# A change to a kernel

A Trainium2 kernel in Tile for eight cores. Each change is traced through the code before it is run; then its result is given, and at the end why.

## The inputs

From the reference program:

~~~python
kernel_name = 'mk_prb_d1_jaxref_r8_e028c8'
~~~

The reference program's inputs, by name, type and shape, before any split over the cores:

~~~text
L0_attn_x: bfloat16 [2, 1024, 128]
L0_attn_W: bfloat16 [128, 256]
L0_attn_b: bfloat16 [256]
L0_attn_gamma: bfloat16 [128]
L0_attn_beta: bfloat16 [128]
L0_ffn_g1: bfloat16 [128]
L0_ffn_g2: bfloat16 [128]
L0_ffn_w_down: bfloat16 [128, 64]
L0_ffn_wq: bfloat16 [64, 64]
L0_ffn_wk: bfloat16 [64, 64]
L0_ffn_wv: bfloat16 [64, 64]
L0_ffn_w_up: bfloat16 [64, 128]
L0_ffn_router_w: bfloat16 [128, 8]
L0_ffn_w1: bfloat16 [8, 128, 256]
L0_ffn_w2: bfloat16 [8, 256, 128]
L0_ffn_w3: bfloat16 [8, 128, 256]
~~~

## The kernel

This version passes the check below.

~~~python
import math
import numpy as np
import ml_dtypes
import concourse.bass as bass
from concourse import mybir
from concourse.replica_groups import get_dma_mask_from_physical
from concourse.libnrt import PhysicalAddress, logical_to_physical_core_id
DT = mybir.dt
ALU = mybir.AluOpType
ACTF = mybir.ActivationFunctionType
AX = mybir.AxisListType
F32, F32R, BF, FH = DT.float32, DT.float32r, DT.bfloat16, DT.float16
S, D, L, H, E, FF = 1024, 128, 64, 16, 8, 256
OFF = 68.0
NS = 32
BIG = 3.0e38
def input_shard_spec():
    return {"L0_attn_x": ("core_a", None, None)}
def _consts():
    bf = ml_dtypes.bfloat16
    p = np.arange(128)
    c0 = (1.0 + 1e-5) ** -0.5
    cen = (np.eye(128) - 1.0 / 128) * c0
    rowmask = (p[:, None] // 16 == np.arange(8)[None, :]).astype(np.float32)
    sel = np.zeros((128, 128), np.float32)
    for h in range(16):
        for e in range(2):
            for d in range(4):
                sel[4 * h + d, 8 * h + 4 * e + d] = 1
    pos = np.arange(S, dtype=np.float32)
    inv = (1.0 / np.float32(10000.0) ** (np.arange(0, 4, 2, dtype=np.float32) / np.float32(4))).astype(np.float32)
    ang = (pos[:, None] * inv[None, :]).astype(np.float32).astype(np.float64)
    co, si = np.cos(ang), np.sin(ang)
    tab = np.stack([co[:, 0], co[:, 0], co[:, 1], co[:, 1], -si[:, 0], si[:, 0], -si[:, 1], si[:, 1]], -1)
    tabk = tab.reshape(8, 128, 8).transpose(1, 0, 2).reshape(128, 64)
    f32c = np.concatenate([cen, rowmask, tabk, np.eye(128)], 1).astype(np.float32)
    hfc = np.eye(128).astype(np.float16).view(bf)
    bfc = np.concatenate([np.eye(128).astype(bf), sel.astype(bf), hfc], 1)
    jf, jb = [], []
    k = np.arange(128)
    i32 = np.arange(32)
    for j in range(4):
        own = tab.reshape(256, 4, 8)[:, j].reshape(2, 128, 8).transpose(1, 0, 2).reshape(128, 16) * 0.5
        m01 = np.where(k[:, None] <= 4 * i32[None, :] + j, BIG, 0.0)
        jf.append(np.concatenate([own, m01], 1))
        smask = np.where(np.arange(512)[None, :] <= 4 * p[:, None] + j, 0.0, -1e30)
        jb.append(smask)
    return f32c, bfc, np.stack(jf).astype(np.float32), np.stack(jb).astype(bf)
def kernel(tc, ins, outs):
    nc = tc.nc
    Pool, PE, DVE, ACT = mybir.EngineType.Pool, mybir.EngineType.PE, mybir.EngineType.DVE, mybir.EngineType.Activation
    V, A, G, T, Y = nc.vector, nc.scalar, nc.gpsimd, nc.tensor, nc.sync
    f32c_n, bfc_n, jf_n, jb_n = _consts()
    f32c_d = nc.inline_tensor(f32c_n, name="c_f32")
    bfc_d = nc.inline_tensor(bfc_n, name="c_bf")
    jf_d = nc.inline_tensor(jf_n, name="c_jf")
    jb_d = nc.inline_tensor(jb_n, name="c_jb")
    x = ins["L0_attn_x"]
    out = outs[0]
    g = lambda n: ins["L0_ffn_" + n]
    a_ = lambda n: ins["L0_attn_" + n]
    with tc.sbuf_pool(name="sb", bufs=1) as sb, tc.sbuf_pool(name="pp", bufs=5) as pp, \
            tc.psum_pool(name="ps", bufs=2) as ps:
        def st(shape, dt=F32, name=None):
            return sb.tile(shape, dt, name=name)
        def psS(dt=F32):
            return ps.tile([128, 1024 if dt == F32 else 2048], dt, name="psS" + str(dt), tag="S")
        def psM(dt=F32):
            return ps.tile([128, 512 if dt == F32 else 1024], dt, name="psM" + str(dt), tag="M")
        every = st([128, 2, 2, 4, 128], BF, "every")
        mine = [st([128, 128], BF, "mine%d" % u) for u in range(2)]
        xt = st([128, 8, 128], BF, "xt")
        xo = st([128, 2, 128], BF, "xo")
        fc = st([128, 328], F32, "fc")
        bc = st([128, 384], BF, "bc")
        jf = st([128, 48], F32, "jf")
        jb = st([128, 512], BF, "jb")
        wd = st([128, 64], BF, "wd")
        g1 = st([128, 1], BF, "g1")
        g2 = st([128, 1], BF, "g2")
        wraw = st([64, 3, 64], BF, "wraw")
        gw = st([128, 256], BF, "gw")
        bcol = st([128, 2], BF, "bcol")
        gam = st([128, 128], BF, "gam")
        bet = st([128, 128], BF, "bet")
        wup = st([64, 128], BF, "wup")
        rw = st([128, 8], BF, "rw")
        w1 = st([128, E, FF], BF, "w1")
        w3 = st([128, E, FF], BF, "w3")
        w2 = st([128, E, 2, 128], BF, "w2")
        xv = x[0].rearrange("(c p) d -> p c d", p=128)
        pid_g = G.partition_id()
        j_g = pid_g % 4
        G.dma_start(out=xo[:], in_=x[0].rearrange("(c p j) d -> p c j d", p=128, j=4)[:, :, bass.ds(j_g, 1), :].rearrange("p c o d -> p c (o d)"))
        G.dma_start(out=jf[:], in_=jf_d[bass.ds(j_g, 1)].rearrange("o p f -> p (o f)"))
        G.dma_start(out=jb[:], in_=jb_d[bass.ds(j_g, 1)].rearrange("o p f -> p (o f)"))
        warm = st([128, 512], BF, "warm")
        onesf = st([128, 1], F32, "onesf")
        dmy = st([128, 1], F32, "dmy")
        V.memset(onesf[:], 1.0)
        A.activation(dmy[:], onesf[:], ACTF.Exp)
        Y.dma_start(out=wd[:], in_=g("w_down")[:, :])
        Y.dma_start(out=g1[:], in_=g("g1").rearrange("(p o) -> p o", o=1))
        Y.dma_start(out=xt[:, 0:4, :], in_=xv[:, 0:4, :])
        Y.dma_start(out=fc[:], in_=f32c_d[:, :])
        for n, w in ((0, "wk"), (1, "wq")):
            Y.dma_start(out=wraw[:, n, :], in_=g(w)[:, :])
        A.dma_start(out=bc[:], in_=bfc_d[:, :])
        A.dma_start(out=wraw[:, 2, :], in_=g("wv")[:, :])
        A.dma_start(out=xt[:, 4:8, :], in_=xv[:, 4:8, :])
        j_v = V.partition_id() % 4
        cen = fc[:, 0:128]
        rmask = fc[:, 128:136]
        tabk = fc[:, 136:200].rearrange("p (c f) -> p c f", c=8)
        idf = fc[:, 200:328]
        hc = bc[:, 256:384].bitcast(FH)
        idb = bc[:, 0:128]
        sel = bc[0:64, 128:256]
        tabq = jf[:, 0:16].rearrange("p (c f) -> p c f", c=2)
        m01 = jf[:, 16:48]
        vaug = st([128, 8, 16, 36], F32R, "vaug")
        kslot = st([128, 8, 16, 16], FH, "kslot")
        qslot = st([128, 2, 16, 16], FH, "qslot")
        mhalf = st([128, 10, 1], F32, "mhalf")
        def rsq(o_, i_, eps):
            n = i_.free_size()
            V.tensor_scalar(out=o_, in0=i_, scalar1=eps, scalar2=None, op0=ALU.add)
            G.tensor_tensor(out=o_, in0=o_, in1=mhalf[:, 0:n, :] if len(o_.shape) == 3 else mhalf[:, 0:n, 0], op=ALU.pow)
        st6 = st([128, 10, 6], F32, "st6")
        mv = st([128, 10, 2], F32, "mv")
        r2 = st([128, 10, 1], F32, "r2")
        rr = st([128, 10, 1], F32, "rr")
        xT = st([128, 10, 128], BF, "xT")
        src = lambda c: xo[:, c, :] if c < 2 else xt[:, c - 2, :]
        def stats(c0, c1):
            for c in range(c0, c1):
                V.bn_stats(out=st6[:, c, :], in_=src(c))
                V.bn_aggr(out=mv[:, c, :], in_=st6[:, c, :])
        def x_transpose(c0, c1, eng):
            pt = psM(BF)
            for c in range(c0, c1):
                T.transpose(pt[:, (c - c0) * 128:(c - c0 + 1) * 128], src(c), idb)
            o_, i_ = xT[:, c0:c1, :], pt[:, 0:128 * (c1 - c0)].rearrange("p (c t) -> p c t", t=128)
            (A.copy(o_, i_) if eng is A else V.tensor_copy(o_, i_))
        wdf = st([128, 64], F32, "wdf")
        wcat = st([64, 5, 64], BF, "wcat")
        g1f = st([128, 1], F32, "g1f")
        wdh = st([64, 128], FH, "wdh")
        wdl = st([64, 128], FH, "wdl")
        whi = st([128, 5, 64], FH, "whi")
        wlo = st([128, 5, 64], FH, "wlo")
        def rope_mul(psk, pss, tb, n, nm):
            kA = st([128, n, 16, 4], F32, nm + "A")
            kB = st([128, n, 16, 4], F32, nm + "B")
            bcst = lambda ap: ap.unsqueeze(2).to_broadcast([128, n, 16, 4])
            V.tensor_tensor(out=kA[:], in0=psk, in1=bcst(tb[:, :, 0:4]), op=ALU.mult)
            V.tensor_tensor(out=kB[:], in0=pss, in1=bcst(tb[:, :, 4:8]), op=ALU.mult)
            return kA, kB
        def rope_add(ab):
            V.tensor_tensor(out=ab[0][:], in0=ab[0][:], in1=ab[1][:], op=ALU.add)
            return ab[0]
        tk = st([128, 8, 8], F32, "tk")
        tq = st([128, 2, 8], F32, "tq")
        KT = st([128, 2, 1024], FH, "KT")
        def kv_mm(c0, c1, alloc):
            pk = alloc()
            n = c1 - c0
            pkv = pk[:, 0:256 * n].rearrange("p (c f) -> p c f", c=n)
            for c in range(c0, c1):
                o_ = pkv[:, c - c0, 0:192].rearrange("p (s f) -> p s f", s=3)
                T.matmul(o_, lhsT=xT[:, 2 + c, :], rhs=whi[:, 0::2, :], start=True, stop=False)
                T.matmul(o_, lhsT=xT[:, 2 + c, :], rhs=wlo[:, 0::2, :], start=False, stop=True)
            return pkv[:, :, 0:192].rearrange("p c (s h d) -> p c s h d", s=3, h=16)
        def k_mul(pkv, c0, c1):
            n = c1 - c0
            V.tensor_tensor(out=tk[:, c0:c1], in0=tabk[:, c0:c1], in1=r2[:, 2 + c0:2 + c1].to_broadcast([128, n, 8]), op=ALU.mult)
            return rope_mul(pkv[:, :, 0], pkv[:, :, 1], tk[:, c0:c1, :], n, "k%d" % c0), c0, c1
        def k_hi(kk):
            ab, c0, c1 = kk
            n = c1 - c0
            rk = rope_add(ab)
            ks_ = kslot[:, c0:c1].rearrange("p c h s -> p (c h) s")
            rk_ = rk[:].rearrange("p c h d -> p (c h) d")
            A.copy(ks_[:, :, 0:8].rearrange("p x (t d) -> p x t d", t=2), rk_.unsqueeze(2).to_broadcast([128, n * 16, 2, 4]))
            return ks_, rk_
        def k_lo(kk):
            ks_, rk_ = kk
            V.tensor_tensor(out=ks_[:, :, 8:12], in0=rk_, in1=ks_[:, :, 0:4], op=ALU.subtract)
        def k_trans(c0, c1):
            n = c1 - c0
            pt = psM(FH)
            for gg in range(2):
                for u in range(n):
                    T.transpose(pt[:, (gg * n + u) * 128:(gg * n + u + 1) * 128],
                                kslot[:, c0 + u, 8 * gg:8 * gg + 8, :].rearrange("p h s -> p (h s)"), hc)
            A.copy(KT[:, :, c0 * 128:c1 * 128], pt[:, 0:256 * n].rearrange("p (a t) -> p a t", a=2))
        def v_part(pkv, c0, c1):
            n = c1 - c0
            rv = st([128, n, 16, 4], F32, "rv%d" % c0)
            V.tensor_tensor(out=rv[:], in0=pkv[:, :, 2], in1=r2[:, 2 + c0:2 + c1, :].unsqueeze(3).to_broadcast([128, n, 16, 4]), op=ALU.mult)
            va = vaug[:, c0:c1].rearrange("p c h e -> p (c h) e")
            rv_ = rv[:].rearrange("p c h d -> p (c h) d")
            G.tensor_copy(va[:, :, 0:4], rv_)
            G.tensor_tensor(out=va[:, :, 4:8], in0=rv_, in1=va[:, :, 0:4].bitcast(F32), op=ALU.subtract)
        def q_mm(u):
            pq = psM()
            o_ = pq[:, 0:128].rearrange("p (s f) -> p s f", s=2)
            T.matmul(o_, lhsT=xT[:, u, :], rhs=whi[:, 1:4:2, :], start=True, stop=False)
            T.matmul(o_, lhsT=xT[:, u, :], rhs=wlo[:, 1:4:2, :], start=False, stop=True)
            return pq[:, 0:128].rearrange("p (c s h d) -> p c s h d", c=1, s=2, h=16)
        def q_hi(pqv, u):
            V.tensor_tensor(out=tq[:, u:u + 1], in0=tabq[:, u:u + 1], in1=r2[:, u:u + 1].to_broadcast([128, 1, 8]), op=ALU.mult)
            rq = rope_add(rope_mul(pqv[:, :, 0], pqv[:, :, 1], tq[:, u:u + 1], 1, "q%d" % u))
            qs_ = qslot[:, u]
            rq_ = rq[:, 0]
            A.copy(qs_.rearrange("p x (t d) -> p x t d", d=4)[:, :, 0:3:2, :], rq_.unsqueeze(2).to_broadcast([128, 16, 2, 4]))
            return qs_, rq_
        def q_lo(qq):
            qs_, rq_ = qq
            V.tensor_tensor(out=qs_[:, :, 4:8], in0=rq_, in1=qs_[:, :, 0:4], op=ALU.subtract)
        qT = st([128, 2, 2, 128], FH, "qT")
        def q_trans(u, evac=True):
            pts = []
            for gg in range(2):
                if gg == 0 or not evac:
                    pt = psM(FH)
                o_ = pt[:, gg * 128:(gg + 1) * 128]
                T.transpose(o_, qslot[:, u, 8 * gg:8 * gg + 8, :].rearrange("p h s -> p (h s)"), hc)
                pts.append(o_)
            if evac:
                A.copy(qT[:, u].rearrange("p a b -> p (a b)"), pt[:, 0:256])
            return pts
        qx = st([128, 2, 16, 128], FH, "qx")
        def q_expand(u, src_, heads, eng):
            for h in heads:
                if eng is V:
                    V.tensor_scalar(out=qx[:, u, h, :], in0=src_(h // 8), scalar1=rmask[:, h % 8:h % 8 + 1], scalar2=None, op0=ALU.mult)
                else:
                    A.activation(qx[:, u, h, :], src_(h // 8), ACTF.Copy, scale=rmask[:, h % 8:h % 8 + 1])
        ksd = st([128, 2, 8, NS], FH, "ksd")
        mxs = st([128, 2, 16], F32, "mxs")
        def sample_mm(u):
            p1 = psM()
            for gg in range(2):
                o_ = p1[:, gg * 8 * NS:(gg + 1) * 8 * NS]
                T.matmul(o_, lhsT=qT[:, u, gg, :], rhs=ksd[:, gg].rearrange("p h k -> p (h k)"), start=True, stop=(u == 1))
                if u == 0:
                    T.matmul(o_.rearrange("p (h k) -> p h k", h=8), lhsT=idb,
                             rhs=jb[:, 0:NS].unsqueeze(1).to_broadcast([128, 8, NS]), start=False, stop=True)
            return p1
        def sample_max(u, p1):
            V.tensor_reduce(out=mxs[:, u, :], in_=p1[:, 0:16 * NS].rearrange("p (h k) -> p h k", h=16), axis=AX.X, op=ALU.max)
            V.tensor_scalar(out=qslot[:, u, :, 12:13], in0=mxs[:, u, :].unsqueeze(2), scalar1=-1.0, scalar2=-OFF, op0=ALU.mult, op1=ALU.add)
        xn = st([128, 8, 128], BF, "xn")
        xnT = st([128, 1024], BF, "xnT")
        xno = st([128, 2, 128], F32, "xno")
        bh = st([128, 3], F32, "bh")
        th = st([128, 1024], F32, "th")
        gv = st([128, 1024], F32, "gv")
        tkk = st([128, 1024], F32, "tkk")
        ga = st([128, 1024], F32, "ga")
        gb = st([128, 1024], F32, "gb")
        hs = st([128, 1024], F32, "hs")
        ho = st([128, 256], F32, "ho")
        base = st([128, 2, 128], F32, "base")
        yy = st([128, 2, 128], F32, "yy")
        mvy = st([128, 2, 2], F32, "mvy")
        sty = st([128, 2, 6], F32, "sty")
        ry = st([128, 2, 1], F32, "ry")
        wup8 = st([128, 128], F32, "wup8")
        g2s = st([128, 1], F32, "g2s")
        wr = st([128, 8], F32, "wr")
        def fill():
            qe = lambda gg: qT[:, 0, gg, :]
            pk4 = kv_mm(4, 6, psM)
            k4 = k_hi(k_mul(pk4, 4, 6))
            yield
            v_part(pk4, 4, 6)
            k_lo(k4)
            k_trans(4, 6)
            pk6 = kv_mm(6, 8, psM)
            k6 = k_hi(k_mul(pk6, 6, 8))
            yield
            v_part(pk6, 6, 8)
            k_lo(k6)
            k_trans(6, 8)
            pq0 = q_mm(0)
            q0 = q_hi(pq0, 0)
            yield
            q_lo(q0)
            q_trans(0)
            xn_(0, 8)
            yield
            p1 = sample_mm(0)
            pt0 = psM(BF)
            for c in range(4):
                T.transpose(pt0[:, c * 128:(c + 1) * 128], xn[:, c, :], idb)
            yield
            sample_max(0, p1)
            V.tensor_copy(xnT[:, 0:512], pt0[:, 0:512])
            pt1 = psM(BF)
            for c in range(4):
                T.transpose(pt1[:, c * 128:(c + 1) * 128], xn[:, 4 + c, :], idb)
            yield
            V.tensor_copy(xnT[:, 512:1024], pt1[:, 0:512])
            q_trans(0)
            yield
            for k in range(2):
                sl_ = slice(k * 512, (k + 1) * 512)
                ph = psM()
                T.matmul(ph[:], lhsT=gw[:, 0:128], rhs=xnT[:, sl_], start=True, stop=True)
                A.activation(th[:, sl_], ph[:], ACTF.Tanh, scale=0.5, bias=bh[:, 0:1])
                G.tensor_scalar(out=th[:, sl_], in0=th[:, sl_], scalar1=0.5, scalar2=0.5, op0=ALU.mult, op1=ALU.add)
                q_expand(0, qe, range(8 * k, 8 * k + 4), V)
                yield
                pk_ = psM()
                T.matmul(pk_[:], lhsT=gw[:, 128:256], rhs=xnT[:, sl_], start=True, stop=True)
                A.activation(tkk[:, sl_], pk_[:], ACTF.Tanh, scale=0.5, bias=bh[:, 1:2])
                G.tensor_scalar(out=ga[:, sl_], in0=tkk[:, sl_], scalar1=-0.5, scalar2=0.5, op0=ALU.mult, op1=ALU.add)
                q_expand(0, qe, range(8 * k + 4, 8 * k + 8), V)
                yield
                V.scalar_tensor_tensor(out=gv[:, sl_], in0=ph[:], scalar=bh[:, 2:3], in1=th[:, sl_], op0=ALU.add, op1=ALU.max)
                yield
                for q in range(2):
                    sq = slice(k * 512 + q * 256, k * 512 + q * 256 + 256)
                    V.scalar_tensor_tensor(out=gb[:, sq], in0=ga[:, sq], scalar=-1.0, in1=gv[:, sq], op0=ALU.add, op1=ALU.mult)
                    V.tensor_tensor_scan(out=hs[:, sq], data0=ga[:, sq], data1=gb[:, sq],
                                         initial=0.0 if k + q == 0 else hs[:, sq.start - 1:sq.start], op0=ALU.mult, op1=ALU.add)
                    yield
            pt = psM()
            T.matmul(pt[:, 0:128], lhsT=sel, rhs=wup[:], start=True, stop=True)
            V.tensor_copy(wup8[:], pt[:, 0:128])
            V.tensor_copy(ho[:].unsqueeze(2), hs[:].rearrange("p (i j) -> p i j", j=4)[:, :, bass.ds(j_v, 1)])
            for c in range(2):
                V.tensor_scalar(out=xno[:, c, :], in0=xo[:, c, :], scalar1=mv[:, c, 0:1], scalar2=rr[:, c, :], op0=ALU.subtract, op1=ALU.mult)
            pt = psM()
            for u in range(2):
                T.transpose(pt[:, u * 128:(u + 1) * 128], ho[:, u * 128:(u + 1) * 128], idf)
            yield
            V.tensor_tensor(out=yy[:], in0=xno[:], in1=pt[:, 0:256].rearrange("p (u d) -> p u d", u=2), op=ALU.subtract)
            for u in range(2):
                V.bn_stats(out=sty[:, u, :], in_=yy[:, u, :])
            for u in range(2):
                V.bn_aggr(out=mvy[:, u, :], in_=sty[:, u, :])
            rsq(ry[:], mvy[:, :, 1:2], 1e-6)
            yield
            for u in range(2):
                V.tensor_scalar(out=base[:, u, :], in0=yy[:, u, :], scalar1=mvy[:, u, 0:1], scalar2=ry[:, u, :], op0=ALU.subtract, op1=ALU.mult)
            G.tensor_tensor(out=base[:], in0=base[:], in1=gam[:].unsqueeze(1).to_broadcast([128, 2, 128]), op=ALU.mult)
            G.tensor_tensor(out=base[:], in0=base[:], in1=bet[:].unsqueeze(1).to_broadcast([128, 2, 128]), op=ALU.add)
            G.tensor_tensor(out=base[:], in0=base[:], in1=xo[:], op=ALU.add)
            yield
        def xn_(c0, c1):
            for c in range(c0, c1):
                V.tensor_scalar(out=xn[:, c, :], in0=xt[:, c, :], scalar1=mv[:, 2 + c, 0:1], scalar2=rr[:, 2 + c, :], op0=ALU.subtract, op1=ALU.mult)
        HPM = {128: 4, 96: 4, 64: 8, 32: 8}
        def attention(u, fillers):
            i0 = 128 * u
            po = ps.tile([36, 4, 128], F32, name="po%d" % u, tag="O")
            todo = []
            nb = 4 * (u + 1)
            for b in range(nb):
                lo = max(0, 32 * b - i0)
                n = 128 - lo
                hp = HPM[n]
                for h0 in range(0, 8, hp):
                    todo.append((b, lo, n, hp, h0))
            N = len(todo)
            spt, Pt = {}, {}
            def S_(t):
                b, lo, n, hp, h0 = todo[t]
                spt[t] = s_ps = psS()
                for k in range(2):
                    ha = h0 + 8 * k
                    T.matmul(s_ps[:, k * 512:k * 512 + hp * n].rearrange("p (h i) -> p h i", h=hp),
                             lhsT=KT[:, ha // 8, b * 128:(b + 1) * 128],
                             rhs=qx[:, u, ha:ha + hp, lo:128], start=True, stop=True)
            def E_(t):
                b, lo, n, hp, h0 = todo[t]
                Pt[t] = P = pp.tile([128, 2, hp, n], F32R, name="P", tag="P")
                A.activation(P[:].rearrange("p a h i -> p a (h i)"),
                             spt[t][:].rearrange("p (a c) -> p a c", a=2)[:, :, 0:hp * n], ACTF.Exp)
                if 32 * b >= i0:
                    v = P[:, :, :, 0:32].rearrange("p a h i -> p (a h) i")
                    V.tensor_tensor(out=v, in0=v.bitcast(F32), in1=m01.unsqueeze(1).to_broadcast([128, 2 * hp, 32]), op=ALU.min)
            def PV_(t):
                b, lo, n, hp, h0 = todo[t]
                for k in range(2):
                    for hh in range(hp):
                        h = h0 + 8 * k + hh
                        gq, p_ = divmod(h, 4)
                        w0 = 36 * h - 9 * p_
                        T.matmul(po[:, gq, lo:128], lhsT=vaug[:, b].rearrange("p h e -> p (h e)")[:, w0:w0 + 36],
                                 rhs=Pt[t][:, k, hh, :], start=(b == 0 and h == 0), stop=(b == nb - 1 and h == 15), skip_group_check=True)
            for t in range(N + 2):
                if t < N:
                    S_(t)
                    E_(t)
                if t >= 2:
                    PV_(t - 2)
                if t >= 1:
                    for f in fillers:
                        next(f, None)
            return po
        xa = st([128, 2, 128], F32, "xa")
        xaT = st([128, 2, 128], F32, "xaT")
        ts = st([128, 2, 128], BF, "ts")
        tT = st([128, 2, 128], BF, "tT")
        ss = st([128, 2, 1], F32, "ss")
        r3 = st([128, 2, 1], F32, "r3")
        jnk = st([128, 2, 128], F32, "jnk")
        gate = st([128, 2, 8], F32, "gate")
        acc = st([128, 2, 128], F32, "acc")
        lg = st([128, 2, 8], F32, "lg")
        m8 = st([128, 2, 8], F32, "m8")
        nb_ = st([128, 2, 1], F32, "nb")
        gs = st([128, 2, 2], F32, "gs")
        oT = st([36, 2, 4, 128], F32, "oT")
        rl = st([128, 2, 16, 1], F32, "rl")
        on = st([128, 2, 16, 8], F32, "on")
        onT = st([128, 2, 128], F32, "onT")
        def chain(u, po):
            A.copy(oT[:, u], po[:])
            pt = psM()
            for gq in range(4):
                T.transpose(pt[:, gq * 36:(gq + 1) * 36], oT[:, u, gq, :], idf[0:36, 0:36])
            yield
            ptv = pt[:, 0:144].rearrange("p (h e) -> p h e", h=16)
            V.reciprocal(rl[:, u], ptv[:, :, 8:9])
            V.tensor_tensor(out=on[:, u], in0=ptv[:, :, 0:8], in1=rl[:, u].to_broadcast([128, 16, 8]), op=ALU.mult)
            pt2 = psM()
            T.transpose(pt2[:, 0:128], on[:, u].rearrange("p h e -> p (h e)"), idf)
            yield
            V.tensor_copy(onT[:, u], pt2[:, 0:128])
            pu = psM()
            T.matmul(pu[:, 0:128], lhsT=onT[:, u], rhs=wup8[:], start=True, stop=True)
            yield
            V.tensor_tensor(out=xa[:, u, :], in0=xno[:, u, :], in1=pu[:, 0:128], op=ALU.add)
            V.scalar_tensor_tensor(out=jnk[:, u, :], in0=xa[:, u, :], scalar=1.0, in1=xa[:, u, :], op0=ALU.mult, op1=ALU.mult, accum_out=ss[:, u, :])
            rsq(r3[:, u, :], ss[:, u, :], 128e-5)
            pt = psM()
            T.transpose(pt[:, 0:128], xa[:, u, :], idf)
            A.copy(xaT[:, u, :], pt[:, 0:128])
            yield
            V.tensor_scalar(out=ts[:, u, :], in0=xa[:, u, :], scalar1=r3[:, u, :], scalar2=None, op0=ALU.mult)
            ptt = psM(BF)
            T.transpose(ptt[:, 0:128], ts[:, u, :], idb)
            pl = psM()
            T.matmul(pl[:, 0:8], lhsT=xaT[:, u, :], rhs=wr[:], start=True, stop=True)
            V.tensor_scalar(out=tT[:, u, :], in0=ptt[:, 0:128], scalar1=g2s[:], scalar2=None, op0=ALU.mult)
            G.tensor_tensor(out=acc[:, u, :], in0=xa[:, u, :], in1=base[:, u, :], op=ALU.add)
            yield
            V.tensor_copy(lg[:, u, :], pl[:, 0:8])
            V.max(out=m8[:, u, :], in_=lg[:, u, :])
            V.tensor_scalar(out=nb_[:, u, :], in0=m8[:, u, 0:1], scalar1=m8[:, u, 1:2], scalar2=r3[:, u, :], op0=ALU.subtract, op1=ALU.mult)
            A.activation(nb_[:, u, :], nb_[:, u, :], ACTF.Tanh, scale=0.5)
            yield
            V.tensor_scalar(out=gs[:, u, 0:1], in0=nb_[:, u, :], scalar1=0.5, scalar2=0.5, op0=ALU.mult, op1=ALU.add)
            V.tensor_scalar(out=gs[:, u, 1:2], in0=nb_[:, u, :], scalar1=-0.5, scalar2=0.5, op0=ALU.mult, op1=ALU.add)
            V.tensor_scalar(out=gate[:, u, :], in0=lg[:, u, :], scalar1=m8[:, u, 0:1], scalar2=gs[:, u, 0:1], op0=ALU.is_equal, op1=ALU.mult)
            V.tensor_scalar(out=lg[:, u, :], in0=lg[:, u, :], scalar1=m8[:, u, 1:2], scalar2=gs[:, u, 1:2], op0=ALU.is_equal, op1=ALU.mult)
            V.tensor_tensor(out=gate[:, u, :], in0=gate[:, u, :], in1=lg[:, u, :], op=ALU.max)
            yield
        def moe(u, fillers):
            hid = {}
            def H_(i):
                ph2 = psS()
                phv = ph2[:].rearrange("p (e w f t) -> p e w f t", e=2, w=2, f=2)
                for q in range(2):
                    for wi, w in enumerate((w1, w3)):
                        for f in range(2):
                            T.matmul(phv[:, q, wi, f], lhsT=w[:, 2 * i + q, f * 128:(f + 1) * 128], rhs=tT[:, u, :], start=True, stop=True)
                pv = ph2[:].rearrange("p (e w c) -> p e w c", e=2, w=2)
                sl = pp.tile([128, 2, 256], BF, name="sl", tag="sl")
                A.activation(sl[:], pv[:, :, 0], ACTF.Silu)
                hid[i] = hd = pp.tile([128, 2, 2, 128], BF, name="hid", tag="hid")
                V.tensor_tensor(out=hd[:].rearrange("p e f t -> p e (f t)"), in0=sl[:], in1=pv[:, :, 1], op=ALU.mult)
            def Y_(i):
                py = ps.tile([128, 512], F32, name="py", tag="O")
                for q in range(2):
                    for f in range(2):
                        T.matmul(py[:, q * 128:(q + 1) * 128], lhsT=hid[i][:, q, f], rhs=w2[:, 2 * i + q, f, :], start=(f == 0), stop=(f == 1))
                for q in range(2):
                    e = 2 * i + q
                    V.scalar_tensor_tensor(out=mine[u][:] if e == E - 1 else acc[:, u, :], in0=py[:, q * 128:(q + 1) * 128],
                                           scalar=gate[:, u, e:e + 1], in1=acc[:, u, :], op0=ALU.mult, op1=ALU.add)
            for i in range(6):
                if i < 4:
                    H_(i)
                for f in fillers:
                    next(f, None)
                if i >= 2:
                    Y_(i - 2)
        with tc.manual_schedule(engines={PE, DVE, ACT, Pool}):
            V.memset(warm[:], 0.0)
            V.memset(vaug[:, 0:4, :, 9:36].bitcast(F32), 0.0)
            G.memset(mhalf[:], -0.5)
            G.memset(kslot[:, :, :, 12:16], 1.0)
            G.memset(qslot[:, :, :, 12:16], 0.0)
            pwm = ps.tile([128, 512], F32, name="pwm", tag="O")
            def heat(n):
                for k in range(n):
                    T.matmul(pwm[:], lhsT=warm[:, 0:128], rhs=warm[:], start=True, stop=True)
            def pw2(c0, c1):
                rsq(r2[:, c0:c1], mv[:, c0:c1, 1:2], 1e-10 / (1 + 1e-5))
            heat(7)
            V.tensor_copy(g1f[:], g1[:])
            V.tensor_scalar(out=wdf[:], in0=wd[:], scalar1=g1f[:], scalar2=None, op0=ALU.mult)
            pw = psM()
            T.matmul(pw[0:64, 0:128], lhsT=wdf[:], rhs=cen, start=True, stop=True)
            A.copy(wdh[:], pw[0:64, 0:128])
            stats(2, 3)
            pw2(2, 3)
            x_transpose(2, 6, A)
            V.tensor_tensor(out=wdl[:], in0=pw[0:64, 0:128], in1=wdh[:], op=ALU.subtract)
            V.tensor_copy(wcat[:, 0:2, :], wraw[:, 0:2, :])
            wsv = wcat[:, 2:4, :].rearrange("p m (a two) -> p (m a) two", two=2)
            wrv = wraw[:, 0:2, :].rearrange("p m (a two) -> p (m a) two", two=2)
            V.tensor_copy(wsv[:, :, 0:1], wrv[:, :, 1:2])
            V.tensor_copy(wsv[:, :, 1:2], wrv[:, :, 0:1])
            V.tensor_copy(wcat[:, 4, :], wraw[:, 2, :])
            heat(1)
            pw = psM()
            T.matmul(pw[:, 0:320], lhsT=wdh[:], rhs=wcat[:].rearrange("p a f -> p (a f)"), start=True, stop=False)
            T.matmul(pw[:, 0:320], lhsT=wdl[:], rhs=wcat[:].rearrange("p a f -> p (a f)"), start=False, stop=True)
            pwv = pw[:, 0:320].rearrange("p (a f) -> p a f", a=5)
            stats(0, 2)
            pw2(0, 2)
            A.copy(whi[:], pwv)
            x_transpose(0, 2, A)
            V.tensor_tensor(out=wlo[:], in0=pwv, in1=whi[:], op=ALU.subtract)
            stats(3, 6)
            pw2(3, 6)
            G.memset(vaug[:, 4:8, :, 9:36].bitcast(F32), 0.0)
            heat(3)
            pk0 = kv_mm(0, 1, psS)
            pq1 = q_mm(1)
            k0 = k_hi(k_mul(pk0, 0, 1))
            q1 = q_hi(pq1, 1)
            pk1 = kv_mm(1, 4, psS)
            k_lo(k0)
            k1 = k_mul(pk1, 1, 4)
            q_lo(q1)
            heat(3)
            k_trans(0, 1)
            q_trans(1)
            x_transpose(6, 10, A)
            k1 = k_hi(k1)
            V.tensor_copy(vaug[:, :, :, 8:9].rearrange("p c h o -> p (c h) o"), onesf[:].unsqueeze(2).to_broadcast([128, 128, 1]))
            heat(3)
            for gg in range(2):
                V.tensor_tensor(out=ksd[:, gg], in0=KT[:, gg, 0:NS].unsqueeze(1).to_broadcast([128, 8, NS]),
                                in1=rmask.unsqueeze(2).to_broadcast([128, 8, NS]), op=ALU.mult)
            p1 = sample_mm(1)
            k_lo(k1)
            k_trans(1, 4)
            heat(5)
            sample_max(1, p1)
            q1p = q_trans(1, False)
            heat(4)
            q_expand(1, lambda gg: q1p[gg], range(0, 4), V)
            q_expand(1, lambda gg: q1p[gg], range(8, 12), A)
            q_expand(1, lambda gg: q1p[gg], range(4, 8), V)
            q_expand(1, lambda gg: q1p[gg], range(12, 16), A)
            v_part(pk0, 0, 1)
            v_part(pk1, 1, 4)
            stats(6, 10)
            pw2(6, 10)
            rsq(rr[:], mv[:, :, 1:2], 1e-5)
            Y.dma_start(out=gw[:], in_=a_("W")[:, :])
            Y.dma_start(out=bcol[:], in_=a_("b").rearrange("(a p) -> p a", a=2))
            Y.dma_start(out=wup[:], in_=g("w_up")[:, :])
            Y.dma_start(out=rw[:], in_=g("router_w")[:, :])
            Y.dma_start(out=g2[:], in_=g("g2").rearrange("(p o) -> p o", o=1))
            Y.dma_start(out=gam[:], in_=a_("gamma")[:].partition_broadcast(128))
            Y.dma_start(out=bet[:], in_=a_("beta")[:].partition_broadcast(128))
            Y.dma_start(out=w1[:], in_=g("w1").rearrange("e d f -> d e f"))
            Y.dma_start(out=w3[:], in_=g("w3").rearrange("e d f -> d e f"))
            Y.dma_start(out=w2[:], in_=g("w2").rearrange("e (a p) d -> p e a d", p=128))
            G.memset(every[:].rearrange("p a b c d -> p (a b c d)").bitcast(F32), 0.0)
            V.tensor_scalar(out=bh[:, 0:2], in0=bcol[:], scalar1=0.5, scalar2=None, op0=ALU.mult)
            V.tensor_scalar(out=bh[:, 2:3], in0=bcol[:, 0:1], scalar1=0.5, scalar2=None, op0=ALU.add)
            V.tensor_scalar(out=g2s[:], in0=g2[:], scalar1=math.sqrt(128.0), scalar2=None, op0=ALU.mult)
            V.tensor_scalar(out=wr[:], in0=rw[:], scalar1=g2s[:], scalar2=None, op0=ALU.mult)
            fl = fill()
            po1 = attention(1, [fl])
            ch1 = chain(1, po1)
            po0 = attention(0, [fl, ch1])
            for _ in fl:
                pass
            for _ in ch1:
                pass
            A.activation(dmy[:], onesf[:], ACTF.Silu)
            ch0 = chain(0, po0)
            with tc.collective(replica_groups=[list(range(8))], shared_outs=[every[:]], sems=2) as cc:
                def gather(u):
                    recv = cc.sems[1 - u]
                    for arm in tc.SwitchCoreId([Pool], n=128):
                        r = arm.logical % 8
                        base_l = arm.logical - r
                        pa = lambda l: logical_to_physical_core_id(l, 0)
                        if r == 0:
                            rinc = sum(bin(get_dma_mask_from_physical(pa(base_l + q), pa(base_l))).count("1") for q in range(1, 8))
                            if u == 1:
                                cc.wait_entry_barrier(synchronizes=[])
                            cc.wait_inc(recv, rinc, acquire=[every[:, u]])
                        else:
                            tgt = pa(base_l)
                            mask = get_dma_mask_from_physical(arm.pa.phys, tgt)
                            ta = PhysicalAddress.from_phys(tgt)
                            cc.remote_dma(every[:, u, r // 4, r % 4, :], mine[u][:], remote_sem=recv, pid=ta.pnc, routing_id=ta.rid, dma_engine_mask=mask)
                def store(u):
                    ov = out.rearrange("b (c p j) d -> c p b j d", c=2, j=4)
                    Y.dma_start(out=ov[u, :, 1], in_=every[:, u, 1])
                    A.dma_start(out=ov[u, :, 0, 1:4], in_=every[:, u, 0, 1:4])
                    Y.dma_start(out=ov[u, :, 0, 0], in_=mine[u][:])
                moe(1, [ch0])
                for _ in ch0:
                    pass
                gather(1)
                moe(0, [])
                gather(0)
            store(1)
            store(0)
~~~

## The check

Each version is built for the chip and then run in the instruction-level simulator with its race detector on. The run must end, and the outputs must be finite and agree with the reference within bounds. A version can fail by a data race, a semaphore race, a deadlock, NaN or inf, wrong values, a read of memory that it has not written, or a refusal by the build. The simulator fills memory that was never written with NaN and refuses most reads of bytes that still belong to an earlier tile. Tile gives a tile its slot at its first write; tiles of one tag take their slots in the order in which the code first writes them, while other ready work may be reordered; a deadlock over slots is found when the kernel is built.

## Change 1, to the kernel above

~~~diff
--- before.py
+++ after.py
@@ -71,7 +71,8 @@
         mine = [st([128, 128], BF, "mine%d" % u) for u in range(2)]
         xt = st([128, 8, 128], BF, "xt")
         xo = st([128, 2, 128], BF, "xo")
-        fc = st([128, 328], F32, "fc")
+        cen = st([128, 128], F32, "cen")
+        fc = st([128, 200], F32, "fc")
         bc = st([128, 384], BF, "bc")
         jf = st([128, 48], F32, "jf")
         jb = st([128, 512], BF, "jb")
@@ -100,19 +101,19 @@
         V.memset(onesf[:], 1.0)
         A.activation(dmy[:], onesf[:], ACTF.Exp)
         Y.dma_start(out=wd[:], in_=g("w_down")[:, :])
-        Y.dma_start(out=g1[:], in_=g("g1").rearrange("(p o) -> p o", o=1))
+        Y.dma_start(out=cen[:], in_=f32c_d[:, 0:128])
         Y.dma_start(out=xt[:, 0:4, :], in_=xv[:, 0:4, :])
-        Y.dma_start(out=fc[:], in_=f32c_d[:, :])
-        for n, w in ((0, "wk"), (1, "wq")):
-            Y.dma_start(out=wraw[:, n, :], in_=g(w)[:, :])
+        Y.dma_start(out=wraw[:, 0, :], in_=g("wk")[:, :])
+        Y.dma_start(out=wraw[:, 1, :], in_=g("wq")[:, :])
+        Y.dma_start(out=fc[:], in_=f32c_d[:, 128:328])
+        A.dma_start(out=g1[:], in_=g("g1").rearrange("(p o) -> p o", o=1))
         A.dma_start(out=bc[:], in_=bfc_d[:, :])
         A.dma_start(out=wraw[:, 2, :], in_=g("wv")[:, :])
         A.dma_start(out=xt[:, 4:8, :], in_=xv[:, 4:8, :])
         j_v = V.partition_id() % 4
-        cen = fc[:, 0:128]
-        rmask = fc[:, 128:136]
-        tabk = fc[:, 136:200].rearrange("p (c f) -> p c f", c=8)
-        idf = fc[:, 200:328]
+        rmask = fc[:, 0:8]
+        tabk = fc[:, 8:72].rearrange("p (c f) -> p c f", c=8)
+        idf = fc[:, 72:200]
         hc = bc[:, 256:384].bitcast(FH)
         idb = bc[:, 0:128]
         sel = bc[0:64, 128:256]
@@ -142,6 +143,8 @@
                 T.transpose(pt[:, (c - c0) * 128:(c - c0 + 1) * 128], src(c), idb)
             o_, i_ = xT[:, c0:c1, :], pt[:, 0:128 * (c1 - c0)].rearrange("p (c t) -> p c t", t=128)
             (A.copy(o_, i_) if eng is A else V.tensor_copy(o_, i_))
+        def pw2(c0, c1):
+            rsq(r2[:, c0:c1], mv[:, c0:c1, 1:2], 1e-10 / (1 + 1e-5))
         wdf = st([128, 64], F32, "wdf")
         wcat = st([64, 5, 64], BF, "wcat")
         g1f = st([128, 1], F32, "g1f")
@@ -230,13 +233,13 @@
             if evac:
                 A.copy(qT[:, u].rearrange("p a b -> p (a b)"), pt[:, 0:256])
             return pts
-        qx = st([128, 2, 16, 128], FH, "qx")
+        qx = [[st([128, 4, 128], FH, "qx%d%d" % (u, i)) for i in range(4)] for u in range(2)]
         def q_expand(u, src_, heads, eng):
             for h in heads:
                 if eng is V:
-                    V.tensor_scalar(out=qx[:, u, h, :], in0=src_(h // 8), scalar1=rmask[:, h % 8:h % 8 + 1], scalar2=None, op0=ALU.mult)
+                    V.tensor_scalar(out=qx[u][h // 4][:, h % 4, :], in0=src_(h // 8), scalar1=rmask[:, h % 8:h % 8 + 1], scalar2=None, op0=ALU.mult)
                 else:
-                    A.activation(qx[:, u, h, :], src_(h // 8), ACTF.Copy, scale=rmask[:, h % 8:h % 8 + 1])
+                    A.activation(qx[u][h // 4][:, h % 4, :], src_(h // 8), ACTF.Copy, scale=rmask[:, h % 8:h % 8 + 1])
         ksd = st([128, 2, 8, NS], FH, "ksd")
         mxs = st([128, 2, 16], F32, "mxs")
         def sample_mm(u):
@@ -272,6 +275,12 @@
         wr = st([128, 8], F32, "wr")
         def fill():
             qe = lambda gg: qT[:, 0, gg, :]
+            k_trans(1, 4)
+            x_transpose(6, 10, A)
+            stats(6, 10)
+            pw2(6, 10)
+            rsq(rr[:], mv[:, :, 1:2], 1e-5)
+            yield
             pk4 = kv_mm(4, 6, psM)
             k4 = k_hi(k_mul(pk4, 4, 6))
             yield
@@ -371,10 +380,11 @@
                 b, lo, n, hp, h0 = todo[t]
                 spt[t] = s_ps = psS()
                 for k in range(2):
-                    ha = h0 + 8 * k
-                    T.matmul(s_ps[:, k * 512:k * 512 + hp * n].rearrange("p (h i) -> p h i", h=hp),
-                             lhsT=KT[:, ha // 8, b * 128:(b + 1) * 128],
-                             rhs=qx[:, u, ha:ha + hp, lo:128], start=True, stop=True)
+                    for q in range(0, hp, 4):
+                        ha = h0 + 8 * k + q
+                        T.matmul(s_ps[:, k * 512 + q * n:k * 512 + (q + 4) * n].rearrange("p (h i) -> p h i", h=4),
+                                 lhsT=KT[:, ha // 8, b * 128:(b + 1) * 128],
+                                 rhs=qx[u][ha // 4][:, :, lo:128], start=True, stop=True)
             def E_(t):
                 b, lo, n, hp, h0 = todo[t]
                 Pt[t] = P = pp.tile([128, 2, hp, n], F32R, name="P", tag="P")
@@ -501,13 +511,11 @@
             def heat(n):
                 for k in range(n):
                     T.matmul(pwm[:], lhsT=warm[:, 0:128], rhs=warm[:], start=True, stop=True)
-            def pw2(c0, c1):
-                rsq(r2[:, c0:c1], mv[:, c0:c1, 1:2], 1e-10 / (1 + 1e-5))
             heat(7)
             V.tensor_copy(g1f[:], g1[:])
             V.tensor_scalar(out=wdf[:], in0=wd[:], scalar1=g1f[:], scalar2=None, op0=ALU.mult)
             pw = psM()
-            T.matmul(pw[0:64, 0:128], lhsT=wdf[:], rhs=cen, start=True, stop=True)
+            T.matmul(pw[0:64, 0:128], lhsT=wdf[:], rhs=cen[:], start=True, stop=True)
             A.copy(wdh[:], pw[0:64, 0:128])
             stats(2, 3)
             pw2(2, 3)
@@ -539,34 +547,29 @@
             q1 = q_hi(pq1, 1)
             pk1 = kv_mm(1, 4, psS)
             k_lo(k0)
-            k1 = k_mul(pk1, 1, 4)
             q_lo(q1)
-            heat(3)
+            heat(2)
             k_trans(0, 1)
             q_trans(1)
-            x_transpose(6, 10, A)
-            k1 = k_hi(k1)
-            V.tensor_copy(vaug[:, :, :, 8:9].rearrange("p c h o -> p (c h) o"), onesf[:].unsqueeze(2).to_broadcast([128, 128, 1]))
+            k1 = k_mul(pk1, 1, 4)
             heat(3)
             for gg in range(2):
                 V.tensor_tensor(out=ksd[:, gg], in0=KT[:, gg, 0:NS].unsqueeze(1).to_broadcast([128, 8, NS]),
                                 in1=rmask.unsqueeze(2).to_broadcast([128, 8, NS]), op=ALU.mult)
             p1 = sample_mm(1)
-            k_lo(k1)
-            k_trans(1, 4)
-            heat(5)
+            k1 = k_hi(k1)
+            heat(3)
             sample_max(1, p1)
             q1p = q_trans(1, False)
-            heat(4)
+            heat(3)
             q_expand(1, lambda gg: q1p[gg], range(0, 4), V)
             q_expand(1, lambda gg: q1p[gg], range(8, 12), A)
             q_expand(1, lambda gg: q1p[gg], range(4, 8), V)
             q_expand(1, lambda gg: q1p[gg], range(12, 16), A)
+            k_lo(k1)
+            V.tensor_copy(vaug[:, :, :, 8:9].rearrange("p c h o -> p (c h) o"), onesf[:].unsqueeze(2).to_broadcast([128, 128, 1]))
             v_part(pk0, 0, 1)
             v_part(pk1, 1, 4)
-            stats(6, 10)
-            pw2(6, 10)
-            rsq(rr[:], mv[:, :, 1:2], 1e-5)
             Y.dma_start(out=gw[:], in_=a_("W")[:, :])
             Y.dma_start(out=bcol[:], in_=a_("b").rearrange("(a p) -> p a", a=2))
             Y.dma_start(out=wup[:], in_=g("w_up")[:, :])
~~~

### Trace

1. The diff hunk by hunk.
 - `cen` becomes its own [128,128] F32 tile; `fc` shrinks from 328 to 200 columns. Total bytes are unchanged.
 - DMAs: `cen` from columns 0:128 and `fc` from 128:328 on sync; `g1` moves to the scalar queue; `rmask`, `tabk`, `idf` are re-indexed by -128.
 - `pw2` moves up beside `x_transpose`.
 - `qx` splits into eight [128,4,128] FH tiles, written by `q_expand` and read by `S_`.
 - `fill()` gains a leading segment (`k_trans(1, 4)`, `x_transpose(6, 10, A)`, stats, `pw2`, `rsq(rr[:]...)`) with its own `yield`.
 - `S_` splits its score matmul by four heads.
 - The main body moves `k_mul`, `k_hi`, `k_lo` of chunk 1 and the ones column, trims `heat`, and drops the code moved to `fill`.

2. Constants. The concatenation is cen 128, rowmask 8, tabk 64, eye 128, or 328 in all. Less 128, the slices are 0:8, 8:72, 72:200, which match the new ones. `cen[:]` is loaded by sync and read by the first `pw` matmul beside F32 `wdf`. `g1` is still loaded before `V.tensor_copy(g1f[:], g1[:])`. This is sound.

3. `qx`. Head h goes to `qx[u][h // 4][:, h % 4, :]`. In `S_` with hp=8, n=64, k=1: q=0 gives ha=8, tile 2, columns 512:768; q=4 gives ha=12, tile 3, columns 768:1024. With n=32 they are 512:640 and 640:768. With hp=4 there is one trip. Does the second `start=True` in a bank spoil the first output? The Trainium skill's PSUM page says such a matmul clears bits, not data, and each output here is complete after one matmul with disjoint columns. The data stay.

4. The M tag in the main body, two slots. From `pq1` on, writes go `pq1`, `k_trans(0,1)`, `q_trans(1)`, `p1`, then two tiles of `q_trans(1, False)`. The second of those needs `p1` free, and `sample_max(1, p1)` precedes it. `q_expand` then frees both for `k_trans(1, 4)` in `fill`. The S tag holds `pk0` and `pk1` until `v_part`, which precedes `S_(0)`. No cycle appears.

5. Is KT ready in attention(1)? The list for u=1 has b=0..4 with n=128 (two entries each, 10), b=5 with n=96 (two), b=6 and b=7 (one each), so N=14. t=0 and t=1 both use b=0, written by `k_trans(0, 1)`. At t=1, after `S_(1)` and `E_(1)`, the first filler call runs `k_trans(1, 4)`; `S_(2)` with b=1 comes afterwards. `k_trans(4, 6)` is in segment 3, at t=3, and `k_trans(6, 8)` in segment 4; b=4 starts at t=8. KT is written in time. `xT[:, 6:10]` and `r2[:, 6:10]` are filled in segment 1, before `kv_mm(4, 6, psM)` in segment 2; `rr` precedes `xn_` in segment 5.

6. The extra `yield` moves every later segment one call later, so each reader elsewhere needs a count. New segments: 1 new; 2 pk4; 3 pk6; 4 pq0; 5 `xn_`; 6 `sample_mm(0)`; 7 `sample_max`; 8 `q_trans(0)`; for k=0: 9 (heads 0-3), 10 (heads 4-7), 11 gv, 12 and 13 scans; for k=1: 14 (heads 8-11), 15 (heads 12-15), 16 gv, 17 and 18 scans; 19 `wup8`, `ho`, `xno`; 20 `yy`; 21 `base`.

7. Is `qx[0]` complete for attention(0)? Attention(1) loops t=0..15 and calls the filler for t=1..15, which is 15 calls. Segment 15 is the last one run, so heads 12-15 are written just before attention(0) begins. It closes with no margin.

8. Does `chain(1)` get its inputs in time? Attention(0) runs with `[fl, ch1]`, fl first in each t. Its list: b=0 and b=1 two entries each, b=2 and b=3 one each, N=6, so t=0..7 with calls at t=1..7.
 - t=1: fl segment 16; ch1 part 1 (oT, transposes).
 - t=2: fl segment 17; ch1 part 2 (`rl`, `on`, `pt2`).
 - t=3: fl segment 18 (last scan); ch1 part 3: `T.matmul(pu[:, 0:128], lhsT=onT[:, u], rhs=wup8[:], start=True, stop=True)`.
 - t=4: fl segment 19, with `V.tensor_copy(wup8[:], pt[:, 0:128])`.
 So the matmul reading `wup8` is written in the program before the only write of `wup8`.

9. Does any other writer of `wup8` exist? It is declared by `st([128, 128], F32, "wup8")`; no memset or DMA names it, and the copy in `fill` is the sole writer. Before the change `wup8` was in segment 18, so it ran at t=3 ahead of ch1 in the same trip; the old order had no slack, and the new segment takes it away. PE is in the manually ordered set, so the matmul is not moved behind the later copy, and dependencies follow traced order: a read traced first gets no edge from a later write.

10. Other shifted readers. `xno` is written in segment 19 at t=4 and read by ch1 part 4 at t=4, after fl, so that holds. `base` is written in segment 21 at t=6 and read in ch1 part 5 by `acc` at t=5, one trip too early: a second read before write. It follows the `wup8` read in the program.

11. Weighing. Constants, the `qx` split, KT order and M slots hold. The certain fault is the matmul on `wup8` at t=3 of attention(0), with `base` at t=5 behind it. The tile has never been written there, so the forecast is a refused read of unwritten memory; NaN in `pu` would be only the consequence of that same read, and wrong ordering in the builder a lesser possibility.

Verdict before the run: it reads memory that it has not written, or goes out of bounds (chance of passing: 4 in 100).

### Result

The version read memory that it had not written, or went out of bounds.

~~~text
concourse.bass_interp.WorkerFailure: Worker process crashed during simulation: 1 (exit code 1), 2 (exit code 1), 3 (exit code 1), 4 (exit code 1), 5 (exit code 1), 6 (exit code 1), 7 (exit code 1), 8 (exit code 1)
Worker 1 raised RuntimeError: Attempt to read data for sbuf tensor wup8_194 (id: 78) accessed memory that's uninitialized
(The other workers' errors are in this exception's `raised`, and on stderr.)
~~~

## Trying a fix

Step 8 found this fault, and step 10 its twin on `base`. The message's `wup8_194` is the tile `wup8`, which worker 1 reads uninitialized. The `yield` added after `rsq(rr[:]...)` sets it off; without it, segments 19 and 21 run one filler call earlier, ahead of their readers.

~~~diff
--- before.py
+++ after.py
@@ -281,5 +281,4 @@
             pw2(6, 10)
             rsq(rr[:], mv[:, :, 1:2], 1e-5)
-            yield
             pk4 = kv_mm(4, 6, psM)
             k4 = k_hi(k_mul(pk4, 4, 6))
~~~

`wup8` is now written at t=3 and `base` at t=5 of attention(0), each before `ch1` in the same trip. The first filler call takes three M tiles: `pk4` reuses the slot that `k_trans(1, 4)` frees by its already traced `A.copy`, so no slot cycle arises. KT for b=1 still precedes `S_(2)`. No space total changes. A race fault that the crash hid remains a small risk. Chance of passing: 91 in 100.

The patched version passed the check.

The run confirms that without the added `yield` the version passes, not run on a chip. The patch cures the fault: `wup8` and `base` are again written before `ch1` reads them. It gives up only the separate filler call, since `pk4` now shares one with the moved work. Writing `wup8` in an earlier segment would be another place to mend, though `base` would then need its own cure.

## Why change 1 failed

The rule has two parts. In the code, each generator advances one segment per call. In the dependency tracking of straight code, a read does not depend on a write traced after it, so a copy traced later gives the earlier matmul nothing to wait for.

Before the change the copy into `wup8` fell in the same trip as its read, and `fl` stands before `ch1` in the list. That order alone protected the lines.

A chip would be harmed (not run): the matmul would take whatever bytes SBUF held, corrupting the u=1 rows.

The trace in hindsight. The forecast was right, by the true cause. Step 8 decided it, resting on step 6's numbering, and the count holds: 14 entries and 15 filler calls in attention(1), 6 entries and 7 calls in attention(0). The result agrees with step 9's finding that no other line writes the tile before the read.

Step 10's second fault is in the failing code as well, but no run reached it. The patched version does not have it, because `base` is finished at t=5, with `fl` ahead of `ch1` in that trip. Step 7's zero margin for heads 12-15 is correct for the failing version; the patched version has one call to spare. No step rested on left-out lines.

To carry over. When a segment is added to one of several generators advanced in step, recount at which call each later write now falls, and compare it with every read in the other generators, in the loops that advance them and after those loops.
